# A change to a kernel

A Trainium2 kernel in raw Bass. Each change is traced through the code before it is run; then its result is given, and at the end why.

## The inputs

From the reference program:

~~~python
kernel_name = 'mk_gps_d1_gnn_r8_853ba5'
~~~

The reference program's inputs, by name, type and shape:

~~~text
x: float32 [12500, 256]
src: int32 [200000]
dst: int32 [200000]
L0_gnn_w1: float32 [256, 256]
L0_gnn_b1: float32 [256]
L0_gnn_gamma: float32 [256]
L0_gnn_beta: float32 [256]
L0_gnn_w2: float32 [256, 256]
L0_gnn_b2: float32 [256]
L0_gnn_w_gcn: float32 [256, 256]
L0_gnn_b_gcn: float32 [256]
L0_mix_wq: float32 [256, 256]
L0_mix_bq: float32 [256]
L0_mix_wk: float32 [256, 256]
L0_mix_bk: float32 [256]
L0_mix_wv: float32 [256, 256]
L0_mix_bv: float32 [256]
L0_mix_wo: float32 [256, 256]
L0_mix_bo: float32 [256]
L0_ffn_W_gat: float32 [256, 16]
L0_ffn_att_src: float32 [4, 4]
L0_ffn_att_dst: float32 [4, 4]
L0_ffn_b_gat: float32 [16]
L0_ffn_ln_gamma: float32 [16]
L0_ffn_ln_beta: float32 [16]
L0_ffn_W1: float32 [4, 256, 512]
L0_ffn_b1: float32 [4, 512]
L0_ffn_W2: float32 [4, 512, 256]
L0_ffn_b2: float32 [4, 256]
L0_ffn_edge_index: int32 [2, 131072]
~~~

## The kernel

This version passes the check below. Parts that the changes do not touch are left out, as marked.

~~~python
from contextlib import ExitStack, nullcontext
import concourse.bass as bass
from concourse import mybir
F32 = mybir.dt.float32
I32 = mybir.dt.int32
U32 = mybir.dt.uint32
U16 = mybir.dt.uint16
BF16 = mybir.dt.bfloat16
ALU = mybir.AluOpType
ACT = mybir.ActivationFunctionType
AX = mybir.AxisListType
N = 12500
D = 256
P = 128
TN = 125
NT = N // TN
SUB = 4
BN = SUB * TN
NB = N // BN
KC = D // P
HD = 32
EPS = 1e-5
E_GCN, GCN_P = 200000, 125
E_GAT, GAT_P = 131072, 128
GCN_C, GAT_C = E_GCN // GCN_P, E_GAT // GAT_P
# ... lines 26 to 31 left out
UNIT_GCN = 1
S_GCN = steps_for(E_GCN, UNIT_GCN)
G_GCN = -(-S_GCN // P)
NE, FF = 4, 512
MC = FF // P
GH = 4
BIG = 1e30
GW = GH * NE
ROW = GW + GH
TROW = ROW + GH
TWIDE = 128
# ... lines 43 to 46 left out
LOW, TOP = 10, 17
EARLY = 21
# ... lines 49 to 55 left out
class Mem:
    def __init__(self, nc, ctx):
        self.nc, self.ctx, self.sems, self.kept = nc, ctx, [], []
# ... lines 59 to 64 left out
            def _(pool):
                for s in self.sems + self.kept:
                    pool.sem_clear(s)
        for s in self.sems:
            self.nc.release_semaphore(s)
    def sb(self, name, shape, dt=F32):
        return self.ctx.enter_context(self.nc.sbuf_tensor(name, shape, dt))
    def ps(self, name, shape, dt=F32):
        return self.ctx.enter_context(self.nc.psum_tensor(name, shape, dt))
    def sem(self, name):
        self.sems.append(self.nc.alloc_semaphore(name))
        return self.sems[-1]
    def gather_sem(self, name):
        self.kept.append(self.nc.alloc_semaphore(name))
        return self.kept[-1]
    def dram(self, name, shape, dt=F32):
        return self.nc.dram_tensor(name, shape, dt).ap()
def constants(nc, m, K):
    K.ident = m.sb("ident", [P, P])
    K.ones = m.sb("ones", [P, P])
    K.before = m.sb("before", [P, P])
    K.iota = m.sb("iota", [P, P])
    K.iota_h = m.sb("iota_h", [P, P], BF16)
    K.head = m.sb("head", [P, P])
    K.part = m.sb("part", [P, 1])
# ... lines 90 to 92 left out
    with nc.Block() as block:
# ... lines 94 to 113 left out
        def _(dve):
            dve.wait_ge(q_s, 5)
            dve.tensor_copy(K.iota[:], iota_i[:]).then_inc(v_s, 1)
            dve.tensor_copy(K.iota_h[:], iota_i[:]).then_inc(v_s, 1)
            dve.tensor_copy(K.part[:], part_i[:]).then_inc(v_s, 1)
            dve.wait_ge(v_s, 3)
def where(eng, flag):
    return nullcontext() if flag is None else eng.If(eng.value_load(flag[:], min_val=0, max_val=1))
def rows_in_two(sp, out, src, sem):
    for p0, p1 in ((0, 120), (120, TN)):
        sp.dma_start(out[p0:p1], src[p0:p1]).then_inc(sem, 16)
def places(nc, K, tag, n_part, cols, tile_h, cnt_all, base, place, unsorted=None):
    with ExitStack() as ctx:
        m = Mem(nc, ctx)
# ... lines 128 to 146 stand in the diff
                        dve.tensor_scalar(eq[q, 0], tile_h[q], K.iota[q, bass.ds(t, 1)], None, ALU.is_equal, ALU.add,
                                          accum_out=cnt[q, bass.ds(t, 1)]).then_inc(counted, 1)
                    dve.wait_ge(summed, 2)
                    dve.tensor_copy(cnt_all[:], ptot[:]).then_inc(chain, 1)
                    dve.wait_ge(chain, 1)
                    dve.tensor_tensor_scan(incl[:], cnt_all[:], cnt_all[:], 0.0, ALU.add, ALU.bypass).then_inc(chain, 1)
                    dve.wait_ge(chain, 2)
                    dve.tensor_tensor(base[:], incl[:], cnt_all[:], ALU.subtract).then_inc(chain, 1)
                    dve.wait_ge(chain, 3)
                    dve.scalar_tensor_tensor(off[q], ppre[q], -1.0, base[q], ALU.add, ALU.add).then_inc(chain, 1)
                    dve.wait_ge(chain, 4)
                    dve.wait_ge(placed, 1)
# ... lines 159 to 191 left out
            def _(pool):
                with where(pool, unsorted):
                    pool.memset(place_f[:], 0.0).then_inc(placed, 1)
            @block.tensor
            def _(pe):
                with where(pe, unsorted):
                    pe.wait_ge(counted, NT + 1)
                    pe.matmul(ptot[:], K.ones[q, :], cnt[q], start=True, stop=True).then_inc(summed, 1)
                    pe.matmul(ppre[q], K.before[q, q], cnt[q], start=True, stop=True).then_inc(summed, 1)
class Scatter:
    def __init__(self, m, tag, pairs, n_part, place, pay):
        self.pairs, self.q, self.place, self.pay = pairs, slice(0, n_part), place, pay
        self.at = m.sb(tag + "_at", [P, HALVES, BATCH], U32)
        self.row = m.sb(tag + "_row", [P, HALVES, BATCH, 2], I32)
        self.staged, self.passed = m.sem(tag + "_staged"), m.sem(tag + "_passed")
        self.sent = [m.gather_sem(f"{tag}_sent{h}") for h in range(HALVES)]
    def run(self, pool, first, rounds):
        q = self.q
        def one(i, h):
# ... lines 211 to 215 left out
            for b in range(BATCH):
                pool.indirect_dma_start(
                    out=self.pairs, out_offset=bass.IndirectOffsetOnAxis(ap=self.at[q, h, b:b + 1], axis=0),
                    in_=self.row[q, h, b, :], in_offset=None).then_inc(self.sent[h], 16)
        one(0, 0)
        one(0, 1)
        with pool.Fori(1, rounds) as i:
            for h in range(HALVES):
                pool.wait_ge(self.sent[h], i * (16 * BATCH))
                one(i, h)
        for h in range(HALVES):
            pool.wait_ge(self.sent[h], 16 * BATCH * rounds)
def scatter_unsorted(nc, K):
    with ExitStack() as ctx:
        scatter = Scatter(Mem(nc, ctx), "gc", K.gcn_pairs, GCN_P, K.gcn_place, K.gcn_pay)
        with nc.Block() as block:
            @block.gpsimd
# ... lines 233 to 310 stand in the diff
        w2 = m.sb("w2", [P, KC, D])
        wgT = m.sb("wgT", [P, KC, D])
# ... lines 313 to 321 stand in the diff
        st6 = m.sb("a_st6", [P, 2, SUB, 6])
# ... lines 323 to 343 stand in the diff
            @block.sync
            def _(sp):
                def load(k):
# ... lines 347 to 360 stand in the diff
                for k in range(NB):
                    if k + 3 < NB:
# ... lines 363 to 380 stand in the diff
                        pe.wait_ge(xnT_s, k * KC)
                    for ch in range(KC):
                        for j in range(SUB):
                            mm = pe.transpose(ptr[:, ch, j * TN:(j + 1) * TN], xn[q, k % 2, j, ch * P:(ch + 1) * P],
                                              K.ident[q, q])
                        mm.then_inc(turned, 1)
                def project(k):
                    pe.wait_ge(xnT_s, (k + 1) * KC)
                    if k:
                        pe.wait_ge(hT_s, k * KC)
                    for o in range(KC):
                        for ch in range(KC):
# ... lines 393 to 427 stand in the diff
                    if k >= 2:
                        act.wait_ge(stored[k % 2], 16 * (k // 2))
                        act.wait_ge(h_s, (k - 1) * KC)
# ... lines 431 to 452 stand in the diff
                    for j in range(SUB):
                        dve.bn_stats(st6[q, s, j], xin[q, k % 3, j]).then_inc(st_s, 1)
                    dve.wait_ge(st_s, (k + 1) * SUB)
                    for j in range(SUB):
                        dve.bn_aggr(mv[q, s, j], st6[q, s, j]).then_inc(mv_s, 1)
                    dve.wait_ge(mv_s, (k + 1) * SUB)
                    dve.tensor_scalar(rs[q, s, :, 0], mv[q, s, :, 1], EPS, None, ALU.add).then_inc(eps_s, 1)
                def normalise(k):
                    s = k % 2
                    dve.wait_ge(root_s, k + 1)
                    dve.reciprocal(rs[q, s, :, 0], rs[q, s, :, 1]).then_inc(rec_s, 1)
                    dve.wait_ge(rec_s, k + 1)
                    if k >= 2:
                        dve.wait_ge(turned, (k - 1) * KC)
                    for j in range(SUB):
                        dve.tensor_scalar(xn[q, s, j], xin[q, k % 3, j], mv[q, s, j, 0:1], rs[q, s, j, 0:1],
                                          ALU.subtract, ALU.mult).then_inc(xn_s, 1)
                def of_h(k):
# ... lines 471 to 503 stand in the diff
                dve.wait_ge(both_s, 2)
                dve.tensor_copy(K.both[:].rearrange("p c f -> p (c f)"), pw[:]).then_inc(v, 1)
                dve.wait_ge(root_s, NB + 1)
                dve.reciprocal(K.dinv[q], deg[q]).then_inc(v, 1)
                dve.wait_ge(both_s, 4)
                dve.tensor_copy(K.b_both[:], pb[:, 0:D]).then_inc(v, 1)
                dve.tensor_copy(K.cnt[:], pb[:, D:D + NT]).then_inc(v, 1)
                dve.wait_ge(v, KC + 4)
def table_rows(nc, K, A):
    with ExitStack() as ctx:
        m = Mem(nc, ctx)
        gb = m.sb("r_gb", [P, 2, KC])
        bn = m.sb("r_bn", [P, KC, 4])
        scale, shift = m.sb("r_scale", [P, KC]), m.sb("r_shift", [P, KC])
# ... lines 518 to 520 left out
        w_s, bn_s, root_s, relu_s, px_s, tmp_s, acc_s = (m.sem("r_" + s) for s in (
            "w", "bn", "root", "relu", "px", "tmp", "acc"))
        out_s = m.sem("r_out")
        q = slice(0, TN)
        G = G_GCN
        wide = P * UNIT_GCN
        ch_start, ch_end, base = (m.sb("t_" + s, [P, NT]) for s in ("start", "end", "base"))
# ... lines 528 to 540 left out
        cols = m.sb("t_cols", [P, 2, 2, P])
        ptr = m.ps("t_ptr", [P, 2, 4, P])
        t_s, split, turned, used, tile_s = (m.sem("t_" + s) for s in ("v", "split", "turned", "used", "tile"))
# ... lines 544 to 546 left out
        def hT(k):
            return K.acc[:].rearrange("p (k j) f -> p k (j f)", j=SUB)[:, k, 0:KC * BN].rearrange("p (c n) -> p c n", c=KC)
        with nc.Block() as block:
# ... lines 550 to 568 left out
            def _(pool):
                pool.wait_ge(t_s, TABLE + 2)
                for g in range(G):
                    pool.indirect_dma_start(out=pair[:, g].rearrange("p a b -> p (a b)"), out_offset=None, in_=K.gcn_pairs,
                                            in_offset=bass.IndirectOffsetOnAxis(ap=first_i[:, g:g + 1], axis=0)
                                            ).then_inc(fetched, 16)
            @block.tensor
            def _(pe):
# ... lines 577 to 586 left out
                def turn(g):
                    pe.wait_ge(split, 2 * (g + 1))
                    if g >= 2:
                        pe.wait_ge(used, 2 * (g - 1))
                    for a in range(2):
                        mm = pe.transpose(ptr[:, g % 2, a], cols[:, g % 2, a], K.ident[:])
                    mm.then_inc(turned, 1)
# ... lines 594 to 598 left out
            def _(act):
# ... lines 600 to 602 left out
                def relu(k):
                    if k >= 2:
                        act.wait_ge(px_s, (k - 1) * 2)
                    for c in range(KC):
                        act.activation(r[:, k % 2, c], hT(k)[:, c], ACT.Relu, bias=shift[:, c:c + 1],
                                       scale=scale[:, c:c + 1]).then_inc(relu_s, 1)
                def rows(k):
# ... lines 610 to 619 left out
            def _(dve):
# ... lines 621 to 631 left out
                def done(ins):
                    n[0] += 1
                    ins.then_inc(t_s, 1)
                    dve.wait_ge(t_s, n[0])
# ... lines 636 to 646 left out
                both = [P, G, NT]
                st = step[:].unsqueeze(2).to_broadcast(both)
# ... lines 649 to 657 left out
                ins = dve.tensor_scalar(first_i[:], first[:], float(E_GCN), None, ALU.min)
# ... lines 659 to 690 left out
def gather_mix(nc, K, A):
    RING, HB = 4, 16
    with ExitStack() as ctx:
        m = Mem(nc, ctx)
        rows = m.sb("g_rows", [P, RING, 4, D])
        hot = m.sb("g_hot", [P, 4, 4, TN])
        ps = m.ps("g_ps", [P, 4, 2, D])
        hot_s, mm_s, add_s = (m.sem("g_" + s) for s in ("hot", "mm", "add"))
        got = [m.gather_sem(f"g_got{h}") for h in range(RING)]
        area = m.sb("m_area", [P, 9148])
        def part(at, size, shape=None, **kw):
            view = area[:, at:at + size]
            return view.rearrange(shape, **kw) if shape else view
        xnT = part(0, 2000, "p (s c n) -> p s c n", s=2, c=KC)
# ... lines 705 to 724 left out
        tile_h = part(2048, 512).bitcast(BF16)
        node_h = part(2560, 512).bitcast(BF16)
        number = part(3072, 1000).bitcast(BF16).rearrange("p (n b) -> p n b", b=HB)
        on = part(4072, 2000).bitcast(BF16).rearrange("p (s n b) -> p s n b", s=2, b=HB)
        ot = part(6072, 1600).bitcast(BF16).rearrange("p (s b n) -> p s b n", s=2, b=HB)
        by_tile = part(7672, TN)
# ... lines 731 to 733 left out
        heads = m.sb("m_heads", [P, KC, P])
# ... lines 735 to 737 left out
        pb = m.ps("m_pb", [P, 512])
        pc = m.ps("m_pc", [P, 512])
        (w_s, one_s, q_s, qe_s, qr_s, qf_s, kv_s, ke_s, vc_s, kf_s, acc_s, mid_s, midp_s) = (m.sem("m_" + s) for s in (
            "w", "one", "q", "qe", "qr", "qf", "kv", "ke", "vc", "kf", "acc", "mid", "midp"))
        (n_s, r_s, rT_s, rc_s, b_s, qs_s, o_s, x_s) = (m.sem("m_" + s) for s in (
            "n", "r", "rT", "rc", "b", "qs", "o", "x"))
        (raw_s, id_s, node_s, tile_s, used, last_s, lastp) = (m.sem("d_" + s) for s in (
            "raw", "id", "node", "tile", "used", "last", "lastp"))
# ... lines 746 to 748 left out
        X = [K.so_x[:, b] for b in range(2)]
        raw = X[1].bitcast(I32).rearrange("p (a c) -> p a c", a=2)
# ... lines 751 to 756 left out
        loaded, made, v, turned, copied, listed, back, sign_s = (m.sem("so_" + x) for x in (
            "loaded", "made", "v", "turned", "copied", "listed", "back", "sign"))
# ... lines 759 to 768 left out
        K.goes, K.opens, K.cut = (flat[:, 4 * HALF - (i + 1) * GC:4 * HALF - i * GC] for i in range(3))
        K.gat_src = own[:, 0:GC].bitcast(U32)
        with nc.Block() as block:
            @block.gpsimd
            def _(pool):
                pool.iota(loops, [[-1, HALF]], base=E_GAT - 1, channel_multiplier=-HALF).then_inc(made, 1)
                pool.iota(odd[:], [[1, 1]], base=0, channel_multiplier=1).then_inc(made, 1)
                for g in range(S_GCN // 4):
                    if g >= RING:
                        pool.wait_ge(mm_s, 2 * (g - RING + 1))
                    for j in range(4):
                        pool.indirect_dma_start(out=rows[:, g % RING, j], out_offset=None, in_=K.table,
                                                in_offset=bass.IndirectOffsetOnAxis(
                                                    ap=K.gcn_srcT[:, 4 * g + j:4 * g + j + 1], axis=0)
                                                ).then_inc(got[g % RING], 16)
# ... lines 784 to 919 left out
                def degrees(i):
                    r, b0 = divmod(4 * i, HB)
                    if b0 == 0:
                        pe.wait_ge(node_s, r + 1)
                        pe.wait_ge(tile_s, r + 1)
                    for b in range(b0, b0 + 4):
                        mm = pe.matmul(pa[0:NT, q], ot[:, r % 2, b], on[:, r % 2, :, b], start=r == 0 and b == 0,
                                       stop=r == half - 1 and b == HB - 1)
                    if b0 + 4 == HB:
                        mm.then_inc(used, 1)
                def turner():
                    def turn(src, h):
                        if h[0]:
                            pe.wait_ge(copied, h[0])
                        for g in range(4):
                            mm = pe.transpose(pt[:, g], src[:, (h[1] * 4 + g) * P:(h[1] * 4 + g + 1) * P], K.ident[:])
                        mm.then_inc(turned, 1)
# ... lines 937 to 1359 left out
        mv = m.sb("c_mv", [P, 2, SUB, 2])
# ... lines 1361 to 1423 left out
                    dve.sem_inc(S["pass"], 1)
# ... lines 1425 to 1427 left out
                    dve.tensor_scalar(rs[0:TN, s, :, 0], mv[0:TN, s, :, 1], EPS, None, ALU.add).then_inc(S["eps"], 1)
# ... lines 1429 to 1448 left out
                dve.tensor_copy(trow[0:TN, :, 0:GW], hg[0:TN]).then_inc(S["row"], 1)
# ... lines 1450 to 1453 left out
                    dve.tensor_reduce(out, prod[0:TN].rearrange(v4, h=GH), AX.X, ALU.add).then_inc(S["row"], 1)
# ... lines 1455 to 1510 left out
def gat_experts(nc, K, A):
    W = 34
# ... lines 1513 to 1515 left out
    with ExitStack() as ctx:
        m = Mem(nc, ctx)
        X = K.expert
        rows = m.sb("n_rows", [P, 3, W, TWIDE])
# ... lines 1520 to 1523 left out
        e_ = m.sb("n_e", [P, GH, W])
# ... lines 1525 to 1532 left out
        py = m.ps("p_py", [P, 2, 2, 512])
        head_s, v, exp_s, max_s, eaten, zeroed = (m.sem("n_" + s) for s in ("head", "v", "exp", "max", "eaten", "zeroed"))
        w_s, up_s, hh_s, down_s, xb_s, ob_s = (m.sem("p_" + s) for s in ("w", "up", "hh", "down", "xb", "ob"))
        got = [m.gather_sem(f"n_got{s}") for s in range(3)]
# ... lines 1537 to 1539 left out
        kept = [m.sem(f"p_kept{s}") for s in range(2)]
# ... lines 1541 to 1544 left out
            def _(pool):
                pool.indirect_dma_start(out=first[:], out_offset=None, in_=K.gtab,
                                        in_offset=bass.IndirectOffsetOnAxis(ap=K.gat_head[:, 0:1], axis=0)
                                        ).then_inc(head_s, 16)
                for c in range(chunks):
                    if c >= 3:
                        pool.wait_ge(eaten, c - 2)
                    for j in range(W):
                        pool.indirect_dma_start(out=rows[:, c % 3, j], out_offset=None, in_=K.gtab,
                                                in_offset=bass.IndirectOffsetOnAxis(
                                                    ap=K.gat_src[:, c * W + j:c * W + j + 1], axis=0)
                                                ).then_inc(got[c % 3], 16)
# ... lines 1557 to 1732 left out
        row = m.sb("f_row", [P, TROW])
        new = m.sb("f_new", [P, TROW])
        two = m.sb("f_two", [P, 2, GH])
        part = m.sb("f_part", [P, 2, ROW])
        pt = m.ps("f_pt", [P, 3, P])
        pb = m.ps("f_pb", [P, 2, ROW])
        turned, v, exp_s, had, sent = (m.sem("f_" + s) for s in ("turned", "v", "exp", "had", "sent"))
        got = m.gather_sem("f_got")
# ... lines 1741 to 1743 left out
            def _(pool):
                pool.indirect_dma_start(out=row[:], out_offset=None, in_=K.gout,
                                        in_offset=bass.IndirectOffsetOnAxis(ap=K.gat_head[:, 1:2], axis=0)
                                        ).then_inc(had, 16)
                pool.wait_ge(v, 19)
                pool.indirect_dma_start(out=K.gout, out_offset=bass.IndirectOffsetOnAxis(ap=K.gat_head[:, 1:2], axis=0),
                                        in_=new[:], in_offset=None).then_inc(sent, 16)
                pool.wait_ge(sent, 16)
                for t in range(NT):
                    pool.indirect_dma_start(out=K.gsum[:, t], out_offset=None, in_=K.gout,
                                            in_offset=bass.IndirectOffsetOnAxis(ap=K.gat_last[:, t:t + 1], axis=0)
                                            ).then_inc(got, 16)
                pool.wait_ge(got, 16 * NT)
            @block.tensor
            def _(pe):
                for a in range(3):
                    mm = pe.transpose(pt[r, a], K.tail[:, a], K.ident[:])
                mm.then_inc(turned, 1)
                pe.wait_ge(v, 10)
                pe.transpose(pb[:, 0], sums[r, 0:P], K.ident[r, r])
                pe.transpose(pb[:, 1], mx[r, 0:P], K.ident[r, r]).then_inc(turned, 1)
            @block.scalar
            def _(act):
                act.wait_ge(v, 7)
                act.activation(wf[r], wf[r], ACT.Exp).then_inc(exp_s, 1)
                act.wait_ge(v, 14)
                act.activation(two[:], two[:], ACT.Exp).then_inc(exp_s, 1)
# ... lines 1771 to 1804 left out
def finale(nc, K, A):
    late, ready = list(range(EARLY, NB)), list(range(EARLY))
# ... lines 1807 to 1812 left out
    RING = 3
    with ExitStack() as ctx:
        m = Mem(nc, ctx)
        X = K.expert
        row = m.sb("e_row", [P, 3, GW])
# ... lines 1818 to 1820 left out
        st = m.sb("e_st", [P, 4, NT])
# ... lines 1822 to 1825 left out
        part = m.sb("z_part", [P, RING, SUB, D])
        y = m.sb("z_y", [P, 2, SUB, D])
        ph = m.ps("z_ph", [P, MC, 512])
        py = m.ps("z_py", [P, 2, 2, 512])
        row_s, v, root, ex = (m.sem("e_" + s) for s in ("row", "v", "root", "exp"))
# ... lines 1831 to 1839 left out
        with nc.Block() as block:
# ... lines 1841 to 1936 left out
            def _(dve):
# ... lines 1938 to 1942 left out
                def wide(ap, width=GW):
# ... lines 1944 to 2012 left out
                                                     ).then_inc(sum_s, 1)
                for kind, i in order:
                    if kind == "ready":
                        weigh_early(i)
                    else:
                        weigh_late(i // NE, i % NE)
def program(nc, A):
    with ExitStack() as ctx:
        m = Mem(nc, ctx)
# ... lines 2022 to 2027 stand in the diff
        K.pre_d = m.dram("pre_d", [NB, TN, SUB, D])
        K.x1_d = m.dram("x1_d", [NB, TN, SUB, D])
        K.table = m.dram("table", [N, D])
        K.gtab = m.dram("gtab", [N, TWIDE])
        K.gout = m.dram("gout", [LIST + P, TROW])
        K.o_d = m.dram("o_d", [EARLY, TN, SUB, NE, D])
        K.list_d = m.dram("list_d", [2 * E_GAT])
        K.gcn_td = m.dram("gcn_td", [G_GCN * P], I32)
        constants(nc, m, K)
        K.dinv = m.sb("dinv", [P, NT])
        K.gat_last = m.sb("gat_last", [P, NT], U32)
        K.gat_head = m.sb("gat_head", [P, 2], U32)
        K.whole = m.sb("gat_whole", [P, 1])
        K.so_x = m.sb("so_x", [P, 2, 2 * HALF])
        K.so_own = m.sb("so_own", [P, GC])
        with ExitStack() as c1:
            m1 = Mem(nc, c1)
            K.gcn_srcT = m1.sb("gcn_srcT", [P, G_GCN * P], U32)
            K.gcn_dstT = m1.sb("gcn_dstT", [P, G_GCN * P])
            K.gcn_tiles = m1.sb("gcn_tiles", [1, G_GCN * P], I32)
            K.acc = m1.sb("acc", [P, NT, D])
            with ExitStack() as c2:
                m2 = Mem(nc, c2)
                K.both = m2.sb("w_both", [P, KC, D])
                K.b_both = m2.sb("b_both", [P, D])
                K.hmv = m2.sb("hmv", [P, KC, 2])
# ... lines 2054 to 2067 stand in the diff
        K.gsum = m.sb("gsum", [P, NT, TROW])
        K.expert = Expert(m)
        with ExitStack() as c3:
            m3 = Mem(nc, c3)
            K.tail = m3.sb("gat_tail", [P, 3, ROW])
            gat_experts(nc, K, A)
            gat_finish(nc, K)
        K.gate = m.sb("gate", [P, NT, NE])
        finale(nc, K, A)
_ARGS = {
    "x": "x", "src": "src", "dst": "dst", "L0_ffn_edge_index": "edge_index",
# ... lines 2079 to 2093 left out
    A = types.SimpleNamespace()
# ... lines 2095 to 2099 left out
        A.__dict__[name] = nc.dram_tensor(f"in_{name}", a.shape, _mybir.dt.from_np(a.dtype), kind="ExternalInput").ap()
    A.out = nc.dram_tensor("out_x", (N, D), _mybir.dt.float32, kind="ExternalOutput").ap()
# ... lines 2102 to 2104 left out
~~~

## The check

Each version is built for the chip and then run in the instruction-level simulator with its race detector on. The run must end, and the outputs must be finite and agree with the reference within bounds. A version can fail by a data race, a semaphore race, a deadlock, NaN or inf, wrong values, a read of memory that it has not written, or a refusal by the build. The simulator fills memory that was never written with NaN and refuses most reads of bytes that still belong to an earlier tile.

## Change 1, to the kernel above

~~~diff
--- before.py
+++ after.py
@@ -128,19 +128,26 @@
         passed = m.sem(tag + "_passed")
         cnt = m.sb(tag + "_cnt", [P, NT])
         eq = m.sb(tag + "_eq", [P, 3, cols], U16)
-        run = K.acc[:].rearrange("p t f -> p (t f)")[:, 0:2 * cols].rearrange("p (r c) -> p r c", r=2)
+        run = K.so_x[:].rearrange("p b c -> p (b c)")[:, 0:2 * cols].rearrange("p (r c) -> p r c", r=2)
+        whole = run[:, 0].bitcast(I32)
         place_f = m.sb(tag + "_place_f", [P, cols])
         incl = m.sb(tag + "_incl", [P, NT])
         off = m.sb(tag + "_off", [P, NT])
         ptot = m.ps(tag + "_ptot", [P, NT])
         ppre = m.ps(tag + "_ppre", [P, NT])
-        counted, summed, chain, placed, marked, ranked, kept = (m.sem(tag + x) for x in (
-            "_counted", "_summed", "_chain", "_placed", "_marked", "_ranked", "_kept"))
+        counted, summed, chain, placed, marked, ranked, kept, named = (m.sem(tag + x) for x in (
+            "_counted", "_summed", "_chain", "_placed", "_marked", "_ranked", "_kept", "_named"))
         q = slice(0, n_part)
         with nc.Block() as block:
             @block.vector
             def _(dve):
                 with where(dve, unsorted):
+                    dst = K.gcn_pay[q, :, 1]
+                    dve.tensor_scalar(whole[q], dst, 1.0 / TN, 0.5 / TN - 0.5, ALU.mult, ALU.add).then_inc(named, 1)
+                    dve.wait_ge(named, 1)
+                    dve.tensor_copy(tile_h[q], whole[q]).then_inc(named, 1)
+                    dve.scalar_tensor_tensor(K.gcn_node[q], whole[q], -float(TN), dst, ALU.mult, ALU.add).then_inc(named, 1)
+                    dve.wait_ge(named, 3)
                     dve.sem_inc(counted, 1)
                     with dve.Fori(0, NT) as t:
                         dve.wait_ge(counted, t + 1)
@@ -233,78 +240,73 @@
             def _(pool):
                 with where(pool, K.unsorted):
                     scatter.run(pool, 0, GCN_C // ROUND)
-def load_edges(nc, m, K, A):
-    K.unsorted = m.sb("unsorted", [1, 1], I32)
-    K.gcn_pay = m.sb("gcn_pay", [P, GCN_C, 2], I32)
-    K.gcn_tile = m.sb("gcn_tile", [P, GCN_C], BF16)
-    K.gcn_node = m.sb("gcn_node", [P, GCN_C], BF16)
+def degrees_unsorted(nc, K):
+    HB = 16
+    rounds = GCN_C // HB
+    c = GCN_P
     with ExitStack() as ctx:
         m = Mem(nc, ctx)
-        scratch = K.acc[:].rearrange("p t f -> p (t f)").bitcast(I32)
-        raw = scratch[:, 0:2 * GCN_C].rearrange("p (a c) -> p a c", a=2)
-        ti = scratch[:, 2 * GCN_C:3 * GCN_C]
-        tail = m.sb("tail", [P, 2], I32)
-        after = m.sb("after", [P, 1], I32)
-        falls = m.sb("falls", [P, GCN_C], BF16)
-        fall = m.sb("fall", [P, 2])
-        pfall = m.ps("pfall", [P, 1])
-        fell = m.sem("le_fell")
-        copied = m.sem("le_copied")
-        loaded, chain, out_s, pad = m.sem("le_loaded"), m.sem("le_chain"), m.sem("le_out"), m.sem("le_pad")
-        c = GCN_P
+        number = m.sb("du_number", [P, TN, HB], BF16)
+        on = m.sb("du_on", [P, TN, HB], BF16)
+        ot = m.sb("du_ot", [P, HB, NT], BF16)
+        blank = m.sb("du_blank", [P, P], BF16)
+        by_tile = m.sb("du_by_tile", [P, TN])
+        deg = m.sb("du_deg", [P, NT])
+        psum = m.ps("du_psum", [P, TN])
+        pturn = m.ps("du_pturn", [P, NT])
+        node_s, tile_s, used, numbered, deg_s, both_s, root_s = (m.sem("du_" + s) for s in (
+            "node", "tile", "used", "numbered", "deg", "both", "root"))
+        q = slice(0, TN)
         with nc.Block() as block:
-            @block.sync
-            def _(sp):
-                sp.dma_start(raw[0:c, 0], A.src.rearrange("(p c) -> p c", p=c)).then_inc(loaded, 16)
-                sp.dma_start(raw[0:c, 1], A.dst.rearrange("(p c) -> p c", p=c)).then_inc(loaded, 16)
-                with nc.allow_non_contiguous_dma(reason="one value per partition"):
-                    sp.dma_start(after[0:c - 1], A.dst.rearrange("(p c) -> p c", p=c)[1:c, 0:1]).then_inc(loaded, 16)
-                sp.wait_ge(copied, 2)
-                sp.dma_start(K.gcn_pairs[0:E_GCN].rearrange("(p c) a -> p c a", p=c), K.gcn_pay[0:c]).then_inc(out_s, 16)
-                sp.wait_ge(pad, 1)
-                sp.dma_start(K.gcn_pairs[E_GCN:E_GCN + P], tail[:]).then_inc(out_s, 16)
-                sp.wait_ge(out_s, 32)
-            @block.gpsimd
-            def _(pool):
-                pool.memset(tail[:, 0:1], 0).then_inc(chain, 1)
-                pool.memset(tail[:, 1:2], -1).then_inc(chain, 1)
-                pool.wait_ge(chain, 2)
-                pool.sem_inc(pad, 1)
+            @block.vector
+            def _(dve):
+                with where(dve, K.unsorted):
+                    dve.memset(blank[:], 0.0).then_inc(numbered, 1)
+                    dve.tensor_copy(number[:], K.iota_h[:, 0:TN].unsqueeze(2).to_broadcast([P, TN, HB])).then_inc(numbered, 1)
+                    dve.wait_ge(numbered, 2)
+                    with dve.Fori(0, rounds) as r:
+                        dve.wait_ge(used, r + 1)
+                        dve.tensor_tensor(on[0:c], number[0:c],
+                                          K.gcn_node[0:c, bass.ds(r * HB, HB)].unsqueeze(1).to_broadcast([c, TN, HB]),
+                                          ALU.is_equal).then_inc(node_s, 1)
+                        wide = [c, HB, NT]
+                        dve.tensor_tensor(ot[0:c], K.iota_h[0:c, 0:NT].unsqueeze(1).to_broadcast(wide),
+                                          K.gcn_tile[0:c, bass.ds(r * HB, HB)].unsqueeze(2).to_broadcast(wide),
+                                          ALU.is_equal).then_inc(tile_s, 1)
+                    dve.wait_ge(used, rounds + 2)
+                    dve.tensor_copy(by_tile[0:NT], psum[0:NT, q]).then_inc(deg_s, 1)
+                    dve.wait_ge(both_s, 1)
+                    dve.tensor_scalar(deg[q], pturn[q], 1.0, None, ALU.add).then_inc(deg_s, 1)
+                    dve.wait_ge(root_s, 1)
+                    dve.reciprocal(K.dinv[q], deg[q]).then_inc(deg_s, 1)
+                    dve.wait_ge(deg_s, 3)
             @block.scalar
             def _(act):
-                act.wait_ge(loaded, 48)
-                for a in range(2):
-                    act.copy(K.gcn_pay[0:c, :, a], raw[0:c, a]).then_inc(copied, 1)
-            @block.vector
-            def _(dve):
-                n = [0]
-                dv = m.sem("le_dve")
-                def done(ins):
-                    n[0] += 1
-                    ins.then_inc(dv, 1)
-                    dve.wait_ge(dv, n[0])
-                dve.wait_ge(loaded, 48)
-                scale, bias = 1.0 / TN, 0.5 / TN - 0.5
-                done(dve.tensor_scalar(ti[0:c], raw[0:c, 1], scale, bias, ALU.mult, ALU.add))
-                done(dve.tensor_copy(K.gcn_tile[0:c], ti[0:c]))
-                done(dve.scalar_tensor_tensor(K.gcn_node[0:c], ti[0:c], -float(TN), raw[0:c, 1], ALU.mult, ALU.add))
-                done(dve.memset(fall[:], 0.0))
-                done(dve.tensor_tensor(falls[0:c, 1:GCN_C], raw[0:c, 1, 1:GCN_C], raw[0:c, 1, 0:GCN_C - 1], ALU.is_lt))
-                done(dve.tensor_reduce(fall[0:c, 0:1], falls[0:c, 1:GCN_C], AX.X, ALU.max))
-                done(dve.tensor_tensor(fall[0:c - 1, 1:2], after[0:c - 1], raw[0:c - 1, 1, GCN_C - 1:GCN_C], ALU.is_lt))
-                done(dve.tensor_tensor(fall[:, 0:1], fall[:, 0:1], fall[:, 1:2], ALU.add))
-                dve.sem_inc(fell, 1)
-                dve.wait_ge(fell, 2)
-                done(dve.tensor_scalar(K.unsorted[:], pfall[0:1], 1.0, None, ALU.min))
+                with where(act, K.unsorted):
+                    act.wait_ge(deg_s, 2)
+                    act.activation(deg[q], deg[q], ACT.Sqrt).then_inc(root_s, 1)
             @block.tensor
             def _(pe):
-                pe.wait_ge(fell, 1)
-                pe.matmul(pfall[:], K.ones[:], fall[:, 0:1], start=True, stop=True).then_inc(fell, 1)
+                with where(pe, K.unsorted):
+                    pe.wait_ge(numbered, 1)
+                    pe.matmul(psum[0:NT, q], blank[0:c, 0:NT], blank[0:c, q], start=True, stop=False).then_inc(used, 1)
+                    with pe.Fori(0, rounds) as r:
+                        pe.wait_ge(node_s, r + 1)
+                        pe.wait_ge(tile_s, r + 1)
+                        for b in range(HB):
+                            mm = pe.matmul(psum[0:NT, q], ot[0:c, b], on[0:c, :, b], start=False, stop=False,
+                                           skip_group_check=True)
+                        mm.then_inc(used, 1)
+                    pe.matmul(psum[0:NT, q], blank[0:c, 0:NT], blank[0:c, q], start=False, stop=True).then_inc(used, 1)
+                    pe.wait_ge(deg_s, 1)
+                    pe.transpose(pturn[q], by_tile[0:NT], K.ident[0:NT, 0:NT]).then_inc(both_s, 1)
+SPAN = 400
+HEADS = E_GCN // SPAN
+OWN = GCN_C // SPAN
+POST = TN + 1
 def first_half(nc, K, A):
-    HB = 16
-    rounds = GCN_C // HB
-    each = rounds // NB
     c = GCN_P
+    DEEP = 3
     with ExitStack() as ctx:
         m = Mem(nc, ctx)
         w1T = m.sb("w1T", [P, KC, D])
@@ -313,9 +315,15 @@
         b1c = m.sb("b1c", [P, KC])
         b2c = m.sb("b2c", [P, KC])
         b2r = m.sb("b2r", [P, KC, P])
-        on = K.so_x[:, 0, 0:TN * HB].bitcast(BF16).rearrange("p (s n b) -> p s n b", s=2, b=HB)
-        ot = K.so_x[:, 1, 0:NT * HB].bitcast(BF16).rearrange("p (s b n) -> p s b n", s=2, b=HB)
-        number = K.so_own[:, 0:TN * HB // 2].bitcast(BF16).rearrange("p (n b) -> p n b", b=HB)
+        late = K.acc[:].rearrange("p t f -> p (t f)")[:, 80 * D:]
+        raw = late[:, 0:2 * GCN_C].bitcast(I32).rearrange("p (a c) -> p a c", a=2)
+        short = late[:, 2 * GCN_C:2 * GCN_C + GCN_C // 2].bitcast(U16)
+        falls = late[:, 2 * GCN_C + GCN_C // 2:3 * GCN_C].bitcast(BF16)
+        room = K.so_x[:].rearrange("p b c -> p (b c)")
+        spread = room[:, 0:HEADS].rearrange("p (k i) -> p k i", i=OWN)
+        met = room[:, HEADS:3 * HEADS].bitcast(BF16).rearrange("p (j h) -> p j h", j=4)
+        rows = room[:, 3 * HEADS:3 * HEADS + DEEP * 2 * SPAN].bitcast(U16).rearrange("p (s j h) -> p s j h", s=DEEP, j=4)
+        seen = K.so_own[:, 0:4 * SPAN // 2].bitcast(BF16).rearrange("p (j h) -> p j h", j=4)
         xin = m.sb("a_xin", [P, 3, SUB, D])
         xn = m.sb("a_xn", [P, 2, SUB, D])
         xnT = m.sb("a_xnT", [P, 2, KC, BN])
@@ -323,21 +331,39 @@
         mv = m.sb("a_mv", [P, 2, SUB, 2])
         rs = m.sb("a_rs", [P, 2, SUB, 2])
         stats = m.sb("a_stats", [P, KC, NB, 6])
-        by_tile = m.sb("a_by_tile", [P, TN])
+        node = m.sb("a_node", [P, NT])
+        minus = m.sb("a_minus", [P, NT])
+        heads = m.sb("a_heads", [P, NT])
+        row = m.sb("a_row", [P, NT], U32)
+        row_f = m.sb("a_row_f", [P, NT])
+        side = m.sb("a_side", [P, NT])
+        inner = m.sb("a_inner", [P, NT])
+        diff = m.sb("a_diff", [P, 2, TN])
         deg = m.sb("a_deg", [P, NT])
+        degree = m.sb("a_degree", [P, NT])
         blank = m.sb("a_blank", [P, TWIDE - TROW])
+        tail = m.sb("tail", [P, 2], I32)
+        after = m.sb("after", [P, 1], I32)
+        fall = m.sb("fall", [P, 2])
         pdeg = m.ps("a_pdeg", [P, 2, P])
+        phead = m.ps("a_phead", [P, HEADS])
         ptr = m.ps("a_ptr", [P, KC, 512])
         ph = m.ps("a_ph", [P, KC, 512])
         pw = m.ps("a_pw", [P, 512])
         pb = m.ps("a_pb", [P, 512])
-        (w_s, both_s, numbered, node_s, tile_s, used, st_s, mv_s, eps_s, root_s, rec_s, xn_s, turned, xnT_s, h_s, hT_s,
-         stat_s, deg_s, v, blank_s) = (m.sem("a_" + s) for s in (
-             "w", "both", "numbered", "node", "tile", "used", "st", "mv", "eps", "root", "rec", "xn", "turned", "xnT",
-             "h", "hT", "stat", "deg", "v", "blank"))
+        (w_s, both_s, bias_s, st_s, mv_s, eps_s, root_s, rec_s, xn_s, turned, xnT_s, h_s, hT_s, stat_s, deg_s, v,
+         blank_s) = (m.sem("a_" + s) for s in (
+             "w", "both", "bias", "st", "mv", "eps", "root", "rec", "xn", "turned", "xnT", "h", "hT", "stat", "deg", "v",
+             "blank"))
+        (dst_s, src_s, short_s, rows_out, pay_s, pairs_out, pad_s, edge_s, fell, spread_s, head_s, met_s, row_s, side_s,
+         node_s, diff_s) = (m.sem("e_" + s) for s in (
+             "dst", "src", "short", "rows_out", "pay", "pairs_out", "pad", "edge", "fell", "spread", "head", "met", "row",
+             "side", "node", "diff"))
         x_in = [m.sem(f"a_x_in{s}") for s in range(3)]
         stored = [m.sem(f"a_stored{s}") for s in range(2)]
+        got = [m.gather_sem(f"a_got{s}") for s in range(DEEP)]
         q = slice(0, TN)
+        z = slice(0, POST)
         def hT(k):
             return K.acc[:].rearrange("p (k j) f -> p k (j f)", j=SUB)[:, k, 0:KC * BN].rearrange("p (c n) -> p c n", c=KC)
         with nc.Block() as block:
@@ -347,14 +373,21 @@
                     if k >= 3:
                         sp.wait_ge(xn_s, (k - 2) * SUB)
                     rows_in_two(sp, xin[:, k % 3], A.x[k * BN:(k + 1) * BN].rearrange("(j p) f -> p j f", p=TN), x_in[k % 3])
+                by_part = A.dst.rearrange("(p c) -> p c", p=c)
+                rows_in_two(sp, raw[:, 1], by_part, dst_s)
                 load(0)
                 for t, a in ((w1T, A.w1T), (w2, A.w2), (wgT, A.wgT)):
                     sp.dma_start(t[:], a.rearrange("(c p) o -> p c o", p=P)).then_inc(w_s, 16)
                 with nc.allow_non_contiguous_dma(reason="biases"):
                     for t, a in ((b1c, A.b1), (b2c, A.b2)):
                         sp.dma_start(t[:], a.rearrange("(c p) -> p c", p=P)).then_inc(w_s, 16)
+                with nc.allow_non_contiguous_dma(reason="one value per partition"):
+                    sp.dma_start(after[0:c - 1], by_part[1:c, 0:1]).then_inc(dst_s, 16)
+                sp.wait_ge(short_s, 1)
+                rows_in_two(sp, K.gcn_dst.rearrange("(p i) h -> p (i h)", p=c), short, rows_out)
                 load(1)
                 load(2)
+                rows_in_two(sp, raw[:, 0], A.src.rearrange("(p c) -> p c", p=c), src_s)
                 sp.wait_ge(blank_s, 1)
                 sp.dma_start(K.gtab.rearrange("(t p) f -> p t f", p=TN)[:, :, TROW:TWIDE],
                              blank[q].unsqueeze(1).to_broadcast([TN, NT, TWIDE - TROW])).then_inc(blank_s, 16)
@@ -363,18 +396,30 @@
                         load(k + 3)
                     sp.wait_ge(xnT_s, (k + 1) * KC)
                     sp.dma_start(K.xnT_d[k], xnT[:, k % 2]).then_inc(stored[k % 2], 16)
+                    if k == 3:
+                        sp.wait_ge(pay_s, 2)
+                        rows_in_two(sp, K.gcn_pairs[0:E_GCN].rearrange("(p c) a -> p c a", p=c), K.gcn_pay, pairs_out)
+                        sp.wait_ge(pad_s, 2)
+                        sp.dma_start(K.gcn_pairs[E_GCN:E_GCN + P], tail[:]).then_inc(pairs_out, 16)
                 for s in range(2):
                     sp.wait_ge(stored[s], 16 * ((NB + 1 - s) // 2))
                 sp.wait_ge(blank_s, 17)
+                sp.wait_ge(pairs_out, 48)
+            @block.gpsimd
+            def _(pool):
+                pool.memset(tail[:, 0:1], 0).then_inc(pad_s, 1)
+                pool.memset(tail[:, 1:2], -1).then_inc(pad_s, 1)
+                pool.wait_ge(rows_out, 32)
+                for g in range(NB):
+                    pool.wait_ge(row_s, g + 1)
+                    if g >= DEEP:
+                        pool.wait_ge(side_s, 4 * (g - DEEP + 1))
+                    for j in range(4):
+                        pool.indirect_dma_start(out=rows[z, g % DEEP, j], out_offset=None, in_=K.gcn_dst,
+                                                in_offset=bass.IndirectOffsetOnAxis(ap=row[z, 4 * g + j:4 * g + j + 1], axis=0)
+                                                ).then_inc(got[g % DEEP], 16)
             @block.tensor
             def _(pe):
-                def degrees(r):
-                    pe.wait_ge(node_s, r + 1)
-                    pe.wait_ge(tile_s, r + 1)
-                    for b in range(HB):
-                        mm = pe.matmul(pdeg[0:NT, 0, q], ot[0:c, r % 2, b], on[0:c, r % 2, :, b], start=r == 0 and b == 0,
-                                       stop=r == rounds - 1 and b == HB - 1)
-                    mm.then_inc(used, 1)
                 def turn(k):
                     pe.wait_ge(xn_s, (k + 1) * SUB)
                     if k:
@@ -393,35 +438,51 @@
                             mm = pe.matmul(ph[:, o, 0:BN], w1T[:, ch, o * P:(o + 1) * P], xnT[:, k % 2, ch],
                                            start=ch == 0, stop=ch == KC - 1)
                         mm.then_inc(h_s, 1)
+                pe.wait_ge(spread_s, 1)
+                pe.matmul(phead[z], K.ones[0:c, z], spread[0:c].rearrange("p k i -> p (k i)"), start=True, stop=True
+                          ).then_inc(head_s, 1)
                 for k in range(NB):
-                    degrees(k * each)
+                    turn(k)
                     if k == 0:
                         pe.wait_ge(w_s, 16 * 5)
-                    turn(k)
-                    degrees(k * each + 1)
-                    degrees(k * each + 2)
                     project(k)
-                    degrees(k * each + 3)
+                    if k == 4:
+                        pe.wait_ge(fell, 1)
+                        pe.matmul(pb[:, 0:1], K.ones[:], fall[:, 0:1], start=True, stop=True).then_inc(fell, 1)
                 for b in range(KC):
                     for a in range(KC):
                         mm = pe.matmul(pw[:, b * D:(b + 1) * D], w2[:, a, b * P:(b + 1) * P], wgT[:, a],
                                        start=a == 0, stop=a == KC - 1, skip_group_check=True)
                 mm.then_inc(both_s, 1)
-                pe.wait_ge(numbered, 1 + KC)
+                pe.wait_ge(bias_s, KC)
+                pe.wait_ge(edge_s, 8)
                 for a in range(KC):
                     mm = pe.matmul(pb[:, 0:D], b2r[:, a], wgT[:, a], start=a == 0, stop=a == KC - 1)
                 mm.then_inc(both_s, 1)
-                pe.wait_ge(deg_s, 1)
-                pe.transpose(pdeg[q, 1, 0:NT], by_tile[0:NT], K.ident[0:NT, 0:NT]).then_inc(both_s, 1)
-                pe.wait_ge(deg_s, 3)
-                pe.matmul(pb[:, D:D + NT], K.ones[q], K.degree[q], start=True, stop=True).then_inc(both_s, 1)
+                pe.wait_ge(diff_s, 4)
+                pe.matmul(pdeg[q, 1, 0:NT], diff[z, 1], row_f[z], start=True, stop=False)
+                pe.matmul(pdeg[q, 1, 0:NT], diff[z, 0], inner[z], start=False, stop=True).then_inc(both_s, 1)
+                pe.wait_ge(deg_s, 2)
+                pe.matmul(pb[:, D:D + NT], K.ones[q], degree[q], start=True, stop=True).then_inc(both_s, 1)
             @block.scalar
             def _(act):
                 def root(k):
                     act.wait_ge(eps_s, k + 1)
                     act.activation(rs[q, k % 2, :, 1], rs[q, k % 2, :, 0], ACT.Sqrt).then_inc(root_s, 1)
+                def inside(g):
+                    act.wait_ge(got[g % DEEP], 64 * (g // DEEP + 1))
+                    if g:
+                        act.wait_ge(side_s, 4 * g)
+                    for j in range(4):
+                        t = 4 * g + j
+                        act.activation(seen[z, j], rows[z, g % DEEP, j], ACT.Sign, bias=minus[z, t:t + 1],
+                                       accum_out=side[z, t:t + 1]).then_inc(side_s, 1)
+                def paired(a):
+                    act.wait_ge((src_s, dst_s)[a], 32)
+                    act.copy(K.gcn_pay[0:c, :, a], raw[0:c, a]).then_inc(pay_s, 1)
                 root(0)
                 act.wait_ge(w_s, 16 * 5)
+                act.wait_ge(node_s, 4)
                 for k in range(NB):
                     if k + 1 < NB:
                         root(k + 1)
@@ -431,22 +492,23 @@
                     for ch in range(KC):
                         act.wait_ge(turned, k * KC + ch + 1)
                         act.copy(xnT[:, k % 2, ch], ptr[:, ch, 0:BN]).then_inc(xnT_s, 1)
+                    if k in (1, 2):
+                        paired(2 - k)
+                    if k >= 3:
+                        inside(k - 3)
+                    if k == 20:
+                        act.wait_ge(pay_s, 2)
+                        act.wait_ge(edge_s, 7)
+                        act.wait_ge(rows_out, 32)
                     for o in range(KC):
                         act.wait_ge(h_s, k * KC + o + 1)
                         act.activation(hT(k)[:, o], ph[:, o, 0:BN], ACT.Identity, bias=b1c[:, o:o + 1]).then_inc(hT_s, 1)
-                act.wait_ge(deg_s, 2)
+                for g in range(NB - 3, NB):
+                    inside(g)
+                act.wait_ge(deg_s, 1)
                 act.activation(deg[q], deg[q], ACT.Sqrt).then_inc(root_s, 1)
             @block.vector
             def _(dve):
-                def onehot(r):
-                    if r >= 2:
-                        dve.wait_ge(used, r - 1)
-                    cols = slice(r * HB, (r + 1) * HB)
-                    dve.tensor_tensor(on[0:c, r % 2], number[0:c], K.gcn_node[0:c, cols].unsqueeze(1).to_broadcast([c, TN, HB]),
-                                      ALU.is_equal).then_inc(node_s, 1)
-                    wide = [c, HB, NT]
-                    dve.tensor_tensor(ot[0:c, r % 2], K.iota_h[0:c, 0:NT].unsqueeze(1).to_broadcast(wide),
-                                      K.gcn_tile[0:c, cols].unsqueeze(2).to_broadcast(wide), ALU.is_equal).then_inc(tile_s, 1)
                 def statistics(k):
                     s = k % 2
                     dve.wait_ge(x_in[k % 3], 32 * (k // 3 + 1))
@@ -471,33 +533,72 @@
                     for o in range(KC):
                         dve.wait_ge(hT_s, k * KC + o + 1)
                         dve.bn_stats(stats[:, o, k], hT(k)[:, o]).then_inc(stat_s, 1)
+                def outside(g):
+                    if g:
+                        dve.wait_ge(met_s, 4 * g)
+                    for j in range(4):
+                        t = 4 * g + j
+                        dve.tensor_scalar(met[z, j], phead[z], node[z, t:t + 1], None, ALU.is_lt, ALU.add,
+                                          accum_out=heads[z, t:t + 1]).then_inc(met_s, 1)
+                def choose(g):
+                    four = slice(4 * g, 4 * g + 4)
+                    dve.wait_ge(met_s, 4 * g + 4)
+                    dve.tensor_scalar(row[z, four], heads[z, four], -1.0, 0.0, ALU.add, ALU.max).then_inc(row_s, 1)
+                def check_order(i):
+                    if i == 0:
+                        dve.wait_ge(dst_s, 48)
+                        dve.memset(fall[:], 0.0).then_inc(edge_s, 1)
+                        dve.tensor_tensor(falls[0:c, 1:GCN_C], raw[0:c, 1, 1:GCN_C], raw[0:c, 1, 0:GCN_C - 1], ALU.is_lt
+                                          ).then_inc(edge_s, 1)
+                    if i == 1:
+                        dve.wait_ge(edge_s, 2)
+                        dve.tensor_reduce(fall[0:c, 0:1], falls[0:c, 1:GCN_C], AX.X, ALU.max).then_inc(edge_s, 1)
+                        dve.tensor_tensor(fall[0:c - 1, 1:2], after[0:c - 1], raw[0:c - 1, 1, GCN_C - 1:GCN_C], ALU.is_lt
+                                          ).then_inc(edge_s, 1)
+                        dve.wait_ge(edge_s, 4)
+                        dve.tensor_tensor(fall[:, 0:1], fall[:, 0:1], fall[:, 1:2], ALU.add).then_inc(edge_s, 3)
+                        dve.wait_ge(edge_s, 7)
+                        dve.sem_inc(fell, 1)
+                    if i == 5:
+                        dve.wait_ge(fell, 2)
+                        dve.tensor_scalar(K.unsorted[:], pb[0:1, 0:1], 1.0, None, ALU.min).then_inc(edge_s, 1)
                 dve.memset(blank[:], 0.0).then_inc(blank_s, 1)
-                dve.tensor_copy(number, K.iota_h[:, 0:TN].unsqueeze(2).to_broadcast([P, TN, HB])).then_inc(numbered, 1)
-                dve.wait_ge(numbered, 1)
-                onehot(0)
+                dve.tensor_scalar(node[:], K.iota[:, 0:NT], float(TN), K.part[:], ALU.mult, ALU.add).then_inc(node_s, 1)
+                dve.tensor_tensor(diff[:, 0], K.ident[:, 1:POST], K.ident[:, 0:TN], ALU.subtract).then_inc(diff_s, 1)
+                dve.wait_ge(node_s, 1)
+                dve.tensor_scalar(minus[:], node[:], -1.0, 0.5, ALU.mult, ALU.add).then_inc(node_s, 3)
+                dve.wait_ge(diff_s, 1)
+                dve.tensor_scalar(diff[:, 1], diff[:, 0], float(SPAN), None, ALU.mult).then_inc(diff_s, 1)
+                dve.wait_ge(dst_s, 32)
+                sample = raw[0:c, 1].rearrange("p (i h) -> p i h", h=SPAN)[:, :, 0]
+                dve.tensor_copy(short[0:c], raw[0:c, 1]).then_inc(short_s, 1)
+                dve.tensor_tensor(spread[0:c], K.ident[0:c, 0:c].unsqueeze(2).to_broadcast([c, c, OWN]),
+                                  sample.unsqueeze(1).to_broadcast([c, c, OWN]), ALU.mult).then_inc(spread_s, 1)
                 statistics(0)
                 normalise(0)
+                dve.wait_ge(head_s, 1)
+                dve.wait_ge(node_s, 4)
                 for k in range(NB):
-                    if k:
-                        onehot(k * each)
                     if k + 1 < NB:
                         statistics(k + 1)
-                    onehot(k * each + 1)
+                    outside(k)
                     if k + 1 < NB:
                         normalise(k + 1)
-                    onehot(k * each + 2)
+                    choose(k)
                     if k:
                         of_h(k - 1)
-                    onehot(k * each + 3)
+                    check_order(k)
                 dve.wait_ge(w_s, 16 * 5)
                 for a in range(KC):
-                    dve.tensor_scalar(b2r[:, a], K.ones[:], b2c[:, a:a + 1], None, ALU.mult).then_inc(numbered, 1)
-                dve.wait_ge(used, rounds)
-                dve.tensor_copy(by_tile[0:NT], pdeg[0:NT, 0, q]).then_inc(deg_s, 1)
+                    dve.tensor_scalar(b2r[:, a], K.ones[:], b2c[:, a:a + 1], None, ALU.mult).then_inc(bias_s, 1)
+                dve.wait_ge(row_s, NB)
+                dve.tensor_copy(row_f[z], row[z]).then_inc(diff_s, 1)
                 of_h(NB - 1)
+                dve.wait_ge(side_s, NT)
+                dve.tensor_scalar(inner[z], side[z], -0.5, 0.5 * SPAN, ALU.mult, ALU.add).then_inc(diff_s, 1)
                 dve.wait_ge(both_s, 3)
                 dve.tensor_scalar(deg[q], pdeg[q, 1, 0:NT], 1.0, None, ALU.add).then_inc(deg_s, 1)
-                dve.tensor_copy(K.degree[q], pdeg[q, 1, 0:NT]).then_inc(deg_s, 1)
+                dve.tensor_copy(degree[q], pdeg[q, 1, 0:NT]).then_inc(deg_s, 1)
                 dve.wait_ge(stat_s, NB * KC)
                 for o in range(KC):
                     dve.bn_aggr(K.hmv[:, o], stats[:, o].rearrange("p n s -> p (n s)")).then_inc(v, 1)
@@ -2022,6 +2123,7 @@
         class K:
             pass
         K.gcn_pairs = m.dram("gcn_pairs", [E_GCN + P, 2], I32)
+        K.gcn_dst = m.dram("gcn_dst", [HEADS, SPAN], U16)
         K.xnT_d = m.dram("xnT_d", [NB, P, KC, BN])
         K.qT_d = m.dram("qT_d", [NB, P, KC, BN])
         K.xfT_d = m.dram("xfT_d", [NB, P, KC, BN])
@@ -2054,14 +2156,18 @@
                 K.cnt = m2.sb("cnt", [P, NT])
                 with ExitStack() as c6:
                     m6 = Mem(nc, c6)
-                    K.degree = m6.sb("degree", [P, NT])
-                    K.base = m6.sb("base", [P, NT])
-                    load_edges(nc, m6, K, A)
+                    K.unsorted = m6.sb("unsorted", [1, 1], I32)
+                    K.gcn_pay = m6.sb("gcn_pay", [P, GCN_C, 2], I32)
+                    first_half(nc, K, A)
                     with ExitStack() as c7:
-                        K.gcn_place = Mem(nc, c7).sb("gcn_place", [P, GCN_C], U32)
+                        m7 = Mem(nc, c7)
+                        K.base = m7.sb("base", [P, NT])
+                        K.gcn_tile = m7.sb("gcn_tile", [P, GCN_C], BF16)
+                        K.gcn_node = m7.sb("gcn_node", [P, GCN_C], BF16)
+                        K.gcn_place = m7.sb("gcn_place", [P, GCN_C], U32)
                         places(nc, K, "gc", GCN_P, GCN_C, K.gcn_tile, K.cnt, K.base, K.gcn_place, K.unsorted)
                         scatter_unsorted(nc, K)
-                    first_half(nc, K, A)
+                        degrees_unsorted(nc, K)
                 table_rows(nc, K, A)
             gather_mix(nc, K, A)
             second_norm(nc, K, A)
~~~

### Trace

1. Hunks in order.
- `places`: `run` moves from `K.acc` to `K.so_x`. `whole`, the semaphore `named` and three DVE operations building `tile_h`/`K.gcn_node` are new.
- `load_edges` goes. `degrees_unsorted` is new, with two PSUM tiles and `du_*` semaphores.
- `first_half` buffers: `raw`, `short`, `falls` in the tail of `K.acc`; `spread`, `met`, `rows` in `K.so_x`; `seen` in `K.so_own`; new small tiles and `phead`.
- `first_half` semaphores: the `e_` set, including `dst_s`, `src_s`, `edge_s`, and `got[3]`.
- SP: loads of dst, `after` and src; stores to `K.gcn_dst` and `K.gcn_pairs`.
- Pool: 25 groups of four gathers. PE: head matmul, order check, degree difference. ACT: `inside`, `paired`. DVE: `outside`, `choose`, `check_order`.
- `program`: the DRAM tensor `gcn_dst`, and `first_half` now runs before `places`.

2. Sizes. `GCN_C` is 1600, `HEADS` 500, `OWN` 4. `late` begins at 80*256 = 20480 and holds 5120 floats. `raw` takes 0..3200, `short` 3200..4000, `falls` 4000..4800, so all fit. In `room`, `spread` ends at 500, `met` at 1500 and `rows` at 1500+2400 = 3900. The iota over HALF with base `E_GAT-1` and 128 partitions suggests HALF = 1024, giving 4096 floats. `seen` needs 800 floats, below the 1000 that the removed `number` took in the same tile.

3. PSUM in `first_half`: pdeg 1, phead 1 (2000 bytes), ptr 2, ph 2, pw 1, pb 1, eight banks in all. Could `phead` straddle a bank after the 1 KiB `pdeg`? The old kernel placed the bank-sized rows of `ptr` right after the same `pdeg` and wrote four 125-column outputs side by side in each, so tiles evidently start on banks. `gather_mix` also uses eight (4 for `ps`, then pa, pt, pb, pc). This closes.

4. Does the arithmetic hold? `spread[p,k,i]` is ident[p,k]*sample[p,i]; summing over p puts dst[k*1600+i*400] in column 4k+i, which is row 4k+i of `gcn_dst`. With h heads below the node, `choose` takes max(h-1, 0). The Sign sum is 400-2L, and `-0.5*side+200` is L. `diff` gives value[m+1]-value[m], and 400 times the row difference is added. On unsorted dst, row is still monotone in the node, and a row step of at least one contributes 400 or more against an inner change of at least -400. The degree therefore never goes negative, and Sqrt is safe.

5. First writes and semaphores at the DMAs. SP issues `rows_in_two(sp, raw[:, 1], by_part, dst_s)`: two DMAs, partitions 0..119 and 120..124, +16 each. Then come `load(0)` and the weights and biases, with no wait among them. Then `sp.dma_start(after[0:c - 1], by_part[1:c, 0:1]).then_inc(dst_s, 16)`. SP's first wait on the way is `sp.wait_ge(short_s, 1)`, which follows all of these. All three `dst_s` DMAs can thus be in flight together, with a total of 48.

6. DVE meanwhile runs `dve.wait_ge(dst_s, 32)` and then copies `raw[0:c, 1]` into `short` and reads `sample`. Which increments make 32? Parts A and B (16+16) were intended. A and `after`, or B and `after`, also make 32, as do partial counts from all three. Does anything force A and B to land before `after`? The Trainium skill's DMA page states that completion is not FIFO per issuing engine, and that DMAs in flight sharing one semaphore can fill each other's count; it asks for one semaphore per in-flight slot. Issue order on SP does not close this question.

7. Could another wait order it indirectly? DVE's earlier waits in this block are `node_s` and `diff_s`, its own increments. `short_s`, which holds SP back, comes after the copy, and it does not hold back `after`, already issued. `act.wait_ge((src_s, dst_s)[a], 32)` in `paired(1)` has the same threshold. Only `dve.wait_ge(dst_s, 48)` in `check_order(0)` is complete, and it comes after `short` and `spread`. The suspicion stands: the wait at 32 can pass with part of `raw[:, 1]` unlanded.

8. Other shared DMA counts. `src_s` totals 32 and is waited at 32. `rows_out` totals 32 and is waited at 32. `pairs_out` is waited only at its total, 48. `w_s` is waited at 80. `x_in` has three semaphores, and a load of k+3 is issued only after `xn_s` for the slot. `got[g % 3]` gets 64 a group, and reuse waits on `side_s`. These close; `dst_s` alone is waited below its total while all its DMAs are outstanding.

9. `raw` against `hT(20)`, which begins at 20*1024 = 20480. ACT waits `pay_s` 2, `edge_s` 7 and `rows_out` 32 first. `edge_s` counts 1+1, then 1+1, then +3 = 7, then 1 = 8, which agrees with PE's wait of 8 before it rewrites `pb`. `spread`'s read precedes DVE's `head_s` wait, so it is covered too.

10. Deadlock check at a middle trip, k = 10. ACT's `inside(7)` needs gather 7, which needs `row_s` 8 from `choose(7)` and `side_s` 20 from `inside(4)`, both earlier. DVE's `of_h(9)` needs ACT's trip 9, with `inside(6)`. PE at k = 4 needs `fell` 1 from `check_order(1)`; DVE's `check_order(5)` needs PE's reply. At the end, `inside(22..24)` need `choose(24)`. No cycle appears.

11. `degrees_unsorted`: the blank matmul gives `used` 1, DVE round r waits r+1, and after 100 rounds plus the closing matmul `used` is 102 = rounds+2. `numbered` 1 is met by the `blank` memset on DVE's queue. `K.gcn_node` and `K.gcn_tile` are written in `places` under the same flag. The middle lines of `places` are left out, so the later use of `run` against `whole` cannot be traced there.

12. Ranking: the count of 32 on `dst_s`, fed by three unordered DMAs, is met first, before any result is formed, and is independent of schedule as an ordering defect. The same gap could be reported as a data race on `raw`, but the ambiguous wait itself is the direct fault. No refusal, deadlock or arithmetic fault was found. The forecast is a semaphore race at `dve.wait_ge(dst_s, 32)`.

Verdict before the run: it fails with a semaphore race (chance of passing: 21 in 100).

### Result

The version failed with a semaphore race.

~~~text
SemaphoreRace: DVE (I-1474) waits for semaphore $120 e_dst >= 32, which can be met by SP (I-90) (incremented it to 16), SP (I-91) (incremented it to 32) and also by SP (I-91) (incremented it to 32), SP (I-99) (incremented it to 48): on hardware the wait may pass after either.
~~~

## Trying a fix

Step 6 found this fault. `e_dst` is `dst_s`: SP I-90 and I-91, counting to 16 and 32, are the two loads of `raw[:, 1]`; SP I-99, counting to 48, loads `after`. DVE I-1474 waits for 32. `after` needs its own count.

~~~diff
--- before.py
+++ after.py
@@ -363,4 +363,5 @@
         stored = [m.sem(f"a_stored{s}") for s in range(2)]
         got = [m.gather_sem(f"a_got{s}") for s in range(DEEP)]
+        after_s = m.sem("e_after")
         q = slice(0, TN)
         z = slice(0, POST)
@@ -383,5 +384,5 @@
                         sp.dma_start(t[:], a.rearrange("(c p) -> p c", p=P)).then_inc(w_s, 16)
                 with nc.allow_non_contiguous_dma(reason="one value per partition"):
-                    sp.dma_start(after[0:c - 1], by_part[1:c, 0:1]).then_inc(dst_s, 16)
+                    sp.dma_start(after[0:c - 1], by_part[1:c, 0:1]).then_inc(after_s, 16)
                 sp.wait_ge(short_s, 1)
                 rows_in_two(sp, K.gcn_dst.rearrange("(p i) h -> p (i h)", p=c), short, rows_out)
@@ -547,5 +548,5 @@
                 def check_order(i):
                     if i == 0:
-                        dve.wait_ge(dst_s, 48)
+                        dve.wait_ge(after_s, 16)
                         dve.memset(fall[:], 0.0).then_inc(edge_s, 1)
                         dve.tensor_tensor(falls[0:c, 1:GCN_C], raw[0:c, 1, 1:GCN_C], raw[0:c, 1, 0:GCN_C - 1], ALU.is_lt
~~~

`dst_s` now totals 32, so the DVE wait and the one in `paired(1)` count both loads of `raw[:, 1]` and nothing else. `check_order(0)` follows that DVE wait and adds the full 16 of `after_s`, before `after` is read. One more semaphore is allocated, and no wait depends on a later event. The remaining risk is a second fault in this large change, above all in left-out lines. Chance of passing: 77 in 100.

The patched version passed the check.

The pass confirms that the count on `dst_s` was the only fault the check finds in this version; the patched version was not run on a chip. The patch cures it: each wait on `dst_s` now stands at its full total of 32, and `after_s` at 16. No order is added before `short` or `spread`, and the load of `after` stays in flight beside the others. It costs one semaphore. Raising the two waits for 32 on `dst_s` to 48 would also close the gap, but it would hold `short` and `spread` back for `after`, which neither reads.

## Why change 1 failed

The rule is in the Trainium skill's DMA page: completion is not FIFO per issuing engine, and DMAs in flight that share a semaphore can fill each other's count. The chip is therefore exposed too (not run): DVE could copy `raw[0:c, 1]` before all destinations arrive. Before the change, `load_edges` also had three loads on one semaphore, but both readers waited for the total, `wait_ge(loaded, 48)`.

The trace in hindsight. The forecast was right. Steps 5 to 7 decided it.

Step 8 does not list `stored`, which is also waited below its total. That count is safe: ACT runs `act.wait_ge(stored[k % 2], 16 * (k // 2))` before it writes `xnT` in trip k, and SP issues store k only after those writes, so the earlier stores of the slot have landed by then. The wait for 1 on `blank_s` is safe as well, since SP issues the DMA that adds 16 only after it.

Step 2's HALF = 1024 was inferred from the printed iota, since its definition is left out, and step 11 left the middle of `places` open. The pass of the patched version shows that the buffers fit and that the check finds no further fault on the paths that it ran.

To carry over. When a DMA is added to a semaphore that already counts others, check every wait below the new total: unless something holds the added DMA back until that wait has passed, or until the DMAs that the wait counts have completed, it can fill the count for one that has not landed.
